# A change to a kernel

A Trainium2 kernel in raw Bass. Each change is traced through the code before it is run; then its result is given, and at the end why.

## The inputs

From the reference program:

~~~python
kernel_name = 'mk_gps_d4_gnn_r32_4ba3d9'
~~~

The reference program's inputs, by name, type and shape:

~~~text
x: float32 [3125, 256]
src: int32 [50000]
dst: int32 [50000]
edge_attr_128: float32 [50000, 128]
edge_type_2: int32 [50000]
L0_gnn_W1: float32 [256, 256]
L0_gnn_att_src1: float32 [4, 64]
L0_gnn_att_dst1: float32 [4, 64]
L0_gnn_b1: float32 [256]
L0_gnn_W2: float32 [256, 256]
L0_gnn_att_src2: float32 [4, 64]
L0_gnn_att_dst2: float32 [4, 64]
L0_gnn_b2: float32 [256]
L0_mix_Wq: float32 [256, 256]
L0_mix_bq: float32 [256]
L0_mix_Wk: float32 [256, 256]
L0_mix_bk: float32 [256]
L0_mix_Wv: float32 [256, 256]
L0_mix_bv: float32 [256]
L0_mix_Wfc: float32 [256, 256]
L0_mix_bfc: float32 [256]
L0_ffn_gate_w: float32 [256, 8]
L0_ffn_gate_b: float32 [8]
L0_ffn_W1: float32 [8, 256, 512]
L0_ffn_b1: float32 [8, 512]
L0_ffn_W2: float32 [8, 512, 256]
L0_ffn_b2: float32 [8, 256]
L1_gnn_W1: float32 [256, 256]
L1_gnn_W2: float32 [256, 256]
L1_mix_w_qkv: float32 [256, 768]
L1_mix_b_qkv: float32 [768]
L1_mix_kln_g: float32 [32]
L1_mix_kln_b: float32 [32]
L1_mix_vln_g: float32 [32]
L1_mix_vln_b: float32 [32]
L1_mix_w1: float32 [256, 256]
L1_mix_b1: float32 [256]
L1_mix_w2: float32 [256, 256]
L1_mix_b2: float32 [256]
L1_ffn_gate_w: float32 [256, 8]
L1_ffn_gate_b: float32 [8]
L1_ffn_w1: float32 [8, 256, 1024]
L1_ffn_b1: float32 [8, 1024]
L1_ffn_w2: float32 [8, 1024, 256]
L1_ffn_b2: float32 [8, 256]
L2_gnn_Wn: float32 [256, 256]
L2_gnn_bn: float32 [256]
L2_gnn_We: float32 [256, 128]
L2_gnn_be: float32 [256]
L2_gnn_attn: float32 [1, 1, 256]
L2_mix_W_qkv: float32 [256, 384]
L2_mix_W_out: float32 [128, 256]
L2_mix_b_out: float32 [256]
L2_ffn_gate_w: float32 [256, 16]
L2_ffn_gate_b: float32 [16]
L2_ffn_w1: float32 [16, 256, 512]
L2_ffn_b1: float32 [16, 512]
L2_ffn_w2: float32 [16, 512, 256]
L2_ffn_b2: float32 [16, 256]
L2_ffn_gamma: float32 [256]
L2_ffn_beta: float32 [256]
L3_gnn_Wk: float32 [2, 256, 256]
L3_gnn_Wq: float32 [2, 256, 256]
L3_gnn_Wv: float32 [2, 256, 256]
L3_gnn_Wa: float32 [2, 256, 256]
L3_gnn_Watt: float32 [2, 32, 2, 8, 8]
L3_gnn_Wmsg: float32 [2, 32, 2, 8, 8]
L3_gnn_pri: float32 [2, 32, 2]
L3_gnn_skip: float32 [2]
L3_mix_w_qkv: float32 [1536, 256]
L3_mix_w_out: float32 [256, 512]
L3_mix_b_out: float32 [256]
L3_ffn_router_w: float32 [8, 256]
L3_ffn_w1: float32 [8, 256, 256]
L3_ffn_b1: float32 [8, 256]
L3_ffn_w2: float32 [8, 256, 256]
L3_ffn_b2: float32 [8, 256]
~~~

## The kernel

This version passes the check below. Parts that the changes do not touch are left out, as marked.

~~~python
from contextlib import ExitStack
import concourse.bass as bass
from concourse import mybir
F32 = mybir.dt.float32
BF16 = mybir.dt.bfloat16
I32 = mybir.dt.int32
U32 = mybir.dt.uint32
ALU = mybir.AluOpType
ACT = mybir.ActivationFunctionType
AX = mybir.AxisListType
N, D, E = 3125, 256, 50000
P = 125
# ... lines 13 to 15 left out
TE = 416
# ... lines 17 to 29 left out
def later(i, n=2):
    return not isinstance(i, int) or i >= n
def piped(eng, count, stages, unroll=4):
    first = -(-(max(lag for lag, _ in stages) + unroll) // unroll) * unroll
    def step(i, u):
        for lag, body in stages:
            if not isinstance(i, int) or 0 <= i - lag < count:
# ... lines 37 to 66 left out
    def sb(self, name, shape, dt=F32):
        return self.ctx.enter_context(self.nc.sbuf_tensor(f"{self.name}_{name}", shape, dt))
    def psum(self, name, shape, dt=F32):
        return self.ctx.enter_context(self.nc.psum_tensor(f"{self.name}_{name}", shape, dt))
    def sem(self, name):
        self.sems.append(self.nc.alloc_semaphore(f"{self.name}_{name}"))
        return self.sems[-1]
# ... lines 74 to 99 left out
def sort_edges(core, keep):
# ... lines 101 to 121 left out
    with Phase(core, "prep") as keep2:
# ... lines 123 to 127 left out
        with Phase(core, "digits") as ph:
# ... lines 129 to 189 left out
            def _(act):
                for i in range(2):
                    act.wait_ge(turned, i + 1)
                    act.copy(rowsb[:, i, :, :], pt[:, :, :]).then_inc(rows_out, 1)
            @block.vector
            def _(v):
# ... lines 196 to 216 left out
                def score(g, b):
                    v.wait_ge(attr_in[b], 16 * (g // 2 + 1) if isinstance(g, int) else 8 * (g - b) + 16)
# ... lines 219 to 292 left out
        with Phase(core, "place") as ph:
# ... lines 294 to 302 left out
            stage = ph.sb("stage", [P, 4, G, 4], I32)
# ... lines 304 to 335 left out
            def _(v):
# ... lines 337 to 339 left out
                def hots(g, b):
                    v.wait_ge(rows_in[b % 2], 32 * (g // 2 + 1) if isinstance(g, int) else 16 * (g - b % 2 + 2))
                    if later(g, 4):
# ... lines 343 to 357 left out
                def run_on(j):
                    def body(g, b):
# ... lines 360 to 363 left out
                        if j or later(g, 1):
# ... lines 365 to 372 left out
                def place(g, b):
# ... lines 374 to 380 left out
                    if later(g, 4):
                        v.wait_ge(scat[b], G * 16 * (g // 4) if isinstance(g, int) else G * 4 * (g - b))
                    v.tensor_copy(pos[:, b, :], posf2[:, :])
                    v.tensor_copy(stage[:, b, :, :], rec[:, bass.ds(g * G, G), :])
# ... lines 385 to 388 left out
            def _(gp):
                def scatter(g, b):
                    gp.wait_ge(placed, g + 1)
                    gp.nop(nofuse=True)
                    for j in range(G):
                        gp.indirect_dma_start(recs, bass.IndirectOffsetOnAxis(ap=pos[:, b, j:j + 1].bitcast(U32), axis=0),
                                              stage[:, b, j, :], None).then_inc(scat[b], 16)
# ... lines 396 to 398 left out
    with Phase(core, "cols") as ph:
        R, J = 104, 4
# ... lines 401 to 458 left out
            for i, m in enumerate((row, first, loc)):
                for j in range(J):
                    mm = pe.transpose(pc[:, i, R * j:R * j + R], m[:, j, :], core.ident[0:R, 0:R])
            mm.then_inc(back, 1)
        @block.vector
        def _(v):
            v.memset(ends[:, :], -2.0)
            v.memset(fl[:, :, :], 0.0)
            v.wait_ge(loaded, 16)
            v.tensor_copy(dcol[:, :], rc[:, :, 1]).then_inc(cols, 1)
            v.tensor_copy(core.e_src[:, :], rc[:, :, 0])
            v.tensor_copy(core.e_srct[:, :], rc[:, :, 2])
            v.tensor_copy(core.e_ee[:, :], rc[:, :, 3].bitcast(F32))
            v.wait_ge(turned, 1)
            v.tensor_copy(drow[:, :, :], pt[:, :, :])
            v.drain()
            v.sem_inc(rows, 1)
            v.wait_ge(windows, 48)
            here, before, after = (win[:, i, :, :] for i in range(3))
            v.tensor_tensor(tl[:, 0, :], here[:, :, 0], before[:, :, 0], ALU.is_equal)
            v.tensor_scalar(tl[:, 2, :], here[:, :, 0], 0.0, None, ALU.is_ge)
            v.tensor_tensor(tl[:, 1, :], here[:, :, 127], before[:, :, 0], ALU.not_equal)
            v.tensor_scalar(loc[:, :, :], here, -62.0, 1.0 / P, ALU.add, ALU.mult)
            v.tensor_scalar(real[:, :, :], here, 0.0, None, ALU.is_ge)
            v.tensor_tensor(back_on[:, :, :], here, before[:, :, 0:1].to_broadcast([R, J, 128]), ALU.is_equal)
            v.tensor_tensor(first[:, :, :], here, before, ALU.not_equal)
            v.tensor_tensor(rst[:, 1, :, :], here, after, ALU.not_equal)
            v.drain()
            v.tensor_tensor(tl[:, 0, :], tl[:, 0, :], tl[:, 2, :], ALU.mult)
            v.tensor_scalar(row[:, :, :], loc[:, :, :], ROUND, -ROUND, ALU.add, ALU.add)
            v.tensor_scalar(rst[:, 0, :, :], first[:, :, :], -BIG, None, ALU.mult)
            v.tensor_scalar(rst[:, 1, :, :], rst[:, 1, :, :], -BIG, None, ALU.mult)
            v.drain()
            v.sem_inc(flagged, 1)
            v.tensor_tensor(first[:, :, :], first[:, :, :], real[:, :, :], ALU.mult)
            v.tensor_tensor(back_on[:, :, :], back_on[:, :, :], real[:, :, :], ALU.mult)
            v.scalar_tensor_tensor(out=loc[:, :, :], in0=row[:, :, :], scalar=-float(P), in1=here, op0=ALU.mult, op1=ALU.add)
            v.scalar_tensor_tensor(out=core.t_dst[:, :], in0=here[:, :, 0], scalar=1.0, in1=tl[:, 0, :], op0=ALU.add, op1=ALU.mult)
            v.drain()
            v.scalar_tensor_tensor(out=row[:, :, :], in0=loc[:, :, :], scalar=1.0, in1=real[:, :, :], op0=ALU.add, op1=ALU.mult)
            v.tensor_scalar(core.t_dst[:, :], core.t_dst[:, :], -1.0, None, ALU.add)
            v.drain()
            v.tensor_scalar(loc[:, :, :], row[:, :, :], -1.0, None, ALU.add)
            v.tensor_scalar(real[:, :, :], row[:, :, :], -1.0, float(P) + 1.0, ALU.mult, ALU.add)
            v.drain()
            v.tensor_tensor(real[:, :, :], real[:, :, :], back_on[:, :, :], ALU.mult)
            v.drain()
            v.tensor_tensor(row[:, :, :], loc[:, :, :], real[:, :, :], ALU.add)
            v.tensor_copy(loc16[:, :, :], loc[:, :, :])
            v.drain()
            v.sem_inc(made, 1)
            v.wait_ge(flags_in, 64)
            v.tensor_tensor(core.t_open[:, :], core.t_open[:, :], tl[:, 0, :], ALU.mult)
            for i in range(2):
                v.tensor_scalar(chain_r[:, 2, :, i], fl[:, i, :], -1.0, BIG, ALU.add, ALU.mult)
            v.memset(chain_r[:, 0, :, 0], 0.0)
            v.tensor_scalar(chain_r[:, 0, :, 1], fl[:, 1, :], -BIG, None, ALU.mult)
            v.tensor_scalar(chain_r[:, 1, :, 0], fl[:, 1, :], -BIG, None, ALU.mult)
            v.tensor_scalar(chain_r[:, 1, :, 1], nxt[:, :], -1.0, BIG, ALU.add, ALU.mult)
            v.drain()
            v.sem_inc(chained, 1)
            v.wait_ge(back, 1)
            v.tensor_copy(core.e_row[:, :], pc[:, 0, 0:TE])
            v.tensor_copy(core.e_first[:, :], pc[:, 1, 0:TE])
            v.tensor_copy(core.e_loc[:, :], pc[:, 2, 0:TE])
def blocks_of(core, engine, first, n):
    _, blks = core.nc.values_load_multi_w_load_instructions(
        core.e_blk[0:1, bass.ds(first, n)], engines=[engine], min_val=0, max_val=NT - 1,
        skip_runtime_bounds_check_because="sort_edges counts the blocks up, from 0 to at most NT - 1")
    return blks
def edge_pass(core, name, kind, H, CT, acc, refs, crow, table, idx, look=None):
    nc = core.nc
    NCH, R, HT = TE // CT, CT * H, CT // 2
    W = table.shape[1]
    F = D if kind == "hgt" else 0
    X = F + D
    WO = D + H + (H if kind == "gat" else 0)
    QT = 1 if kind == "ee" else CT // 4
    LT = BF16 if kind == "gat" else F32
    with Phase(core, name) as ph:
# ... lines 539 to 545 stand in the diff
        raw = ph.sb("raw", [128, 2, CT, H])
        x = ph.sb("x", [128, 2, CT, H])
        out = ph.psum("out", [P + 1, 4, 512])
        rows = ph.psum("rows", [R, 512])
        back = ph.psum("back", [128, 512])
        backv = back[:, 0:R].rearrange("p (t h) -> p t h", h=H)
        if kind != "ee":
            hot = ph.sb("hot", [128, 2, CT * 128], LT)
            found = ph.psum("found", [128, 2, 512])
        if kind == "gat":
            sums = ph.sb("sums", [128, CT, H])
            parts = ph.sb("parts", [P, NT, H, 3], BF16)
            left = ph.sb("left", [P, 2, NT, H])
        if kind == "ee":
            ex = ph.sb("ex", [128, 2, CT])
        s_ix, s_parts = ph.sem("ix"), ph.sem("parts")
        s_g = [ph.sem(f"g{b}") for b in range(4)]
        s_loc = [ph.sem(f"loc{b}") for b in range(2)]
        s_mask = [ph.sem(f"mask{b}") for b in range(2)]
        s_kept = [ph.sem(f"kept{b}") for b in range(2)]
        s_hot, s_found, s_prod, s_raw, s_rows, s_top, s_back, s_x, s_ex, s_msg, s_here, s_out, s_staged, s_added = (
            ph.sem(n) for n in ("hot", "found", "prod", "raw", "rows", "top", "back", "x", "ex", "msg", "here", "out", "staged", "added"))
        block = ph.block()
        def every(k, b, n, per):
            return per * (k // n + 1) if isinstance(k, int) else per // n * (k - b % n + n)
        @block.gpsimd
        def _(gp):
            def indices(k, b):
                gp.tensor_copy(ix[:, b, :], idx[:, bass.ds(k * CT, CT)]).then_inc(s_ix, 1)
            def gather(k, b):
                if later(k, 4):
                    gp.wait_ge(s_out, CT * (k - 3))
                gp.wait_ge(s_ix, k + 1)
                gp.nop(nofuse=True)
                for j in range(CT):
                    gp.indirect_dma_start(g[:, b % 4, j, 0:W], None, table,
                                          bass.IndirectOffsetOnAxis(ap=ix[:, b, j:j + 1].bitcast(U32), axis=0)).then_inc(s_g[b % 4], 16)
            piped(gp, NCH, [(0, indices), (1, gather)], 8)
        @block.sync
        def _(sp):
            def load_masks(k, b):
                if later(k):
                    sp.wait_ge(s_top, k - 1)
                    sp.nop(nofuse=True)
                for i in range(2):
                    sp.dma_start(masks[:, b % 2, i, :], core.resets[i, bass.ds(k * CT, CT), :].unsqueeze(1).to_broadcast([CT, H, 128])
                                 ).then_inc(s_mask[b % 2], 16)
            def load_locs(k, b):
                if later(k):
                    sp.wait_ge(s_found, k - 1)
                sp.dma_start(hot[:, b % 2, :], (core.locrow16 if kind == "gat" else core.locrow)[bass.ds(k * CT * 128, CT * 128)].partition_broadcast(128)).then_inc(s_loc[b % 2], 16)
# ... lines 597 to 603 stand in the diff
                sp.wait_ge(s_kept[h], 16 * NCH)
        @block.tensor
        def _(pe):
            def find(k, b):
                pe.wait_ge(s_hot, k + 1)
                if isinstance(k, int) and k == 0:
                    pe.wait_ge(s_parts, 1)
                if later(k):
                    pe.wait_ge(s_raw, k - 1)
                for j in range(CT):
                    if j % 4 == 0:
                        blks = blocks_of(core, mybir.EngineType.PE, k * CT + j, 4)
                    mm = pe.matmul(found[:, b % 2, j * 3 * H:(j + 1) * 3 * H], hot[0:P, b % 2, 128 * j:128 * j + 128],
                                   parts[:, bass.ds(blks[j % 4], 1), :, :].rearrange("p o h s -> p (o h s)"), start=True, stop=True)
                mm.then_inc(s_found, 1)
            def queries(k, b):
                pe.wait_ge(s_hot, k + 1)
                blks = blocks_of(core, mybir.EngineType.PE, k * CT, CT)
                if later(k, 1):
                    pe.wait_ge(s_prod, k)
                for h in range(2):
                    for j in range(HT):
                        mm = pe.matmul(found[:, h, j * D:j * D + D], hot[0:P, b % 2, 128 * (h * HT + j):128 * (h * HT + j) + 128],
                                       look[:, bass.ds(blks[h * HT + j], 1), :].rearrange("p o c -> p (o c)"), start=True, stop=True)
                mm.then_inc(s_found, 1)
            def turn(k, b):
                pe.wait_ge(s_raw, k + 1)
                if later(k, 1):
                    pe.wait_ge(s_top, k)
                pe.transpose(rows[:, 0:128], raw[:, b % 2, :, :].rearrange("p t h -> p (t h)"), core.ident[:, :]).then_inc(s_rows, 1)
            def turn_back(k, b):
                pe.wait_ge(s_top, k + 1)
                if later(k, 1):
                    pe.wait_ge(s_x, k)
                pe.nop(nofuse=True)
                pe.transpose(back[:, 0:R], top[:, b % 2, :], core.ident[0:R, 0:R]).then_inc(s_back, 1)
            def total(h):
                def body(k, b):
                    if h == 0:
                        pe.wait_ge(s_here, QT * (k + 1))
                        if kind != "ee":
                            pe.wait_ge(s_msg, QT * (k + 1))
                    for t in range(h * HT, h * HT + HT):
                        if later(k, 1) or t >= 4:
                            pe.wait_ge(s_staged, CT * k + t - 3)
                        pe.matmul(out[:, t % 4, 0:WO], here[:, b % 2, t, :], g[:, b, t, F:F + WO], start=True, stop=True).then_inc(s_out, 1)
                return body
            if kind == "ee":
                piped(pe, NCH, [(0, turn), (1, total(0)), (0, turn_back), (1, total(1))])
            elif kind == "gat":
                piped(pe, NCH, [(1, turn), (2, total(0)), (1, turn_back), (2, total(1)), (0, find)])
            else:
                piped(pe, NCH, [(2, total(0)), (2, total(1)), (1, turn), (0, queries), (1, turn_back)])
        @block.scalar
        def _(act):
            def one_hot(k, b):
                act.wait_ge(s_loc[b % 2], every(k, b, 2, 16))
                act.activation(hot[:, b % 2, :], hot[:, b % 2, :], ACT.Abs, bias=core.minusp[:, 0:1])
                act.drain()
                act.activation(hot[:, b % 2, :], hot[:, b % 2, :], ACT.Relu, bias=core.ones[:, 0:1], scale=-1.0).then_inc(s_hot, 1)
            def exponent(k, b):
                act.wait_ge(s_x, k + 1)
                to = ex[:, b % 2, :].unsqueeze(2) if kind == "ee" else g[:, b, :, X:X + H]
# ... lines 667 to 678 stand in the diff
            elif kind == "hgt":
                piped(act, NCH, [(3, take(0)), (3, take(1)), (2, exponent), (0, one_hot)])
            else:
                piped(act, NCH, [(1, take(0)), (0, exponent), (1, take(1))])
        @block.vector
        def _(v):
            if kind == "gat":
                v.tensor_copy(parts[:, :, :, 0], look)
                v.drain()
                v.tensor_tensor(left[:, 0, :, :], look, parts[:, :, :, 0], ALU.subtract)
                v.drain()
                v.tensor_copy(parts[:, :, :, 1], left[:, 0, :, :])
                v.drain()
                v.tensor_tensor(left[:, 1, :, :], left[:, 0, :, :], parts[:, :, :, 1], ALU.subtract)
                v.drain()
                v.tensor_copy(parts[:, :, :, 2], left[:, 1, :, :]).then_inc(s_parts, 1)
            v.memset(acc[:, :, 0:WO], 0.0)
            v.drain()
            def score(k, b):
                v.wait_ge(s_g[b], every(k, b, 4, 16 * CT))
                if later(k):
                    v.wait_ge(s_back, k - 1)
                    v.wait_ge(s_x, k - 1)
                r = raw[:, b % 2, :, :]
                if kind == "gat":
                    v.wait_ge(s_found, k + 1)
                    v.tensor_reduce(sums[:, :, :], found[:, b % 2, 0:3 * R].rearrange("p (t h s) -> p t h s", h=H, s=3), AX.X, ALU.add)
                    v.drain()
                    v.tensor_tensor(sums[:, :, :], sums[:, :, :], g[:, b, :, D:D + H], ALU.add)
                    v.drain()
                    v.scalar_tensor_tensor(out=r, in0=sums[:, :, :], scalar=0.2, in1=sums[:, :, :], op0=ALU.mult, op1=ALU.max).then_inc(s_raw, 1)
                elif kind == "ee":
                    e = g[:, b, :, D + 1:D + 2]
                    v.tensor_tensor(e, e, core.e_ee[:, bass.ds(k * CT, CT)].unsqueeze(2), ALU.add)
                    v.drain()
                    v.scalar_tensor_tensor(out=r, in0=e, scalar=0.01, in1=e, op0=ALU.mult, op1=ALU.max).then_inc(s_raw, 1)
                else:
                    v.wait_ge(s_found, k + 1)
                    kw = g[:, b, :, 0:D]
                    v.tensor_tensor(kw, kw, found[:, :, :].rearrange("p h (t c) -> p (h t) c", c=D), ALU.mult).then_inc(s_prod, 1)
                    v.drain()
                    v.tensor_reduce(r, g[:, b, :, 0:D].rearrange("p t (h d) -> p t h d", h=H), AX.X, ALU.add).then_inc(s_raw, 1)
            def scan(k, b):
                v.wait_ge(s_rows, k + 1)
                v.wait_ge(s_mask[b % 2], every(k, b, 2, 32))
                if later(k):
                    v.wait_ge(s_back, k - 1)
                v.tensor_tensor_scan(fwd[:, :], masks[:, b % 2, 0, :], rows[:, 0:128], -BIG, ALU.add, ALU.max)
            def scan_back(k, b):
                v.drain()
                v.tensor_tensor_scan(top[:, b % 2, ::-1], masks[:, b % 2, 1, ::-1], fwd[:, ::-1], -BIG, ALU.add, ALU.max).then_inc(s_top, 1)
            def edges_here(q):
                def body(k, b):
                    if q == 0 and later(k):
                        v.wait_ge(s_out, CT * (k - 1))
                    v.tensor_tensor(here[:, b % 2, 4 * q:4 * q + 4, :], core.iota[:, 0:P + 1].unsqueeze(1).to_broadcast([128, 4, P + 1]),
                                    core.e_row[:, bass.ds(k * CT + 4 * q, 4)].unsqueeze(2).to_broadcast([128, 4, P + 1]), ALU.is_equal
                                    ).then_inc(s_here, 1)
                return body
            def half_here(q):
                def body(k, b):
                    if q == 0 and later(k):
                        v.wait_ge(s_out, CT * (k - 1))
                    ins = v.tensor_tensor(here[:, b % 2, HT * q:HT * q + HT, :], core.iota[:, 0:P + 1].unsqueeze(1).to_broadcast([128, HT, P + 1]),
                                          core.e_row[:, bass.ds(k * CT + HT * q, HT)].unsqueeze(2).to_broadcast([128, HT, P + 1]), ALU.is_equal)
                    if q == 1:
                        ins.then_inc(s_here, 1)
                return body
            def weighed_here(q):
                def body(k, b):
                    if q == 0:
                        v.wait_ge(s_ex, k + 1)
                        if later(k):
                            v.wait_ge(s_out, CT * (k - 1))
                    for t in (2 * q, 2 * q + 1):
                        ins = v.tensor_scalar(here[:, b % 2, t, :], core.iota[:, 0:P + 1], core.e_row[:, bass.ds(k * CT + t, 1)], ex[:, b % 2, t:t + 1],
                                              ALU.is_equal, ALU.mult)
                    if q == 3:
                        ins.then_inc(s_here, 1)
                return body
            def less(k, b):
                v.wait_ge(s_back, k + 1)
                if later(k):
                    v.wait_ge(s_ex, k - 1)
                if kind == "gat":
                    v.tensor_tensor(g[:, b, :, D + H:WO], backv, core.e_first[:, bass.ds(k * CT, CT)].unsqueeze(2).to_broadcast([128, CT, H]), ALU.mult)
                v.tensor_tensor(x[:, b % 2, :, :], raw[:, b % 2, :, :], backv, ALU.subtract).then_inc(s_x, 1)
                v.tensor_copy(refs[:, :, bass.ds(k, 1)].rearrange("r s o -> r (s o)"), top[:, b % 2, 0:128:127])
            def weigh(q):
                def body(k, b):
                    if q == 0:
                        v.wait_ge(s_ex, k + 1)
                    m = g[:, b, 4 * q:4 * q + 4, F:X].rearrange("p g (h d) -> p g h d", h=H)
                    v.tensor_tensor(m, m, g[:, b, 4 * q:4 * q + 4, X:X + H].unsqueeze(3).to_broadcast([128, 4, H, D // H]), ALU.mult).then_inc(s_msg, 1)
                return body
            blks = [None] * CT
            def add(t):
                def body(k, b):
                    if t % HT == 0:
                        blks[t:t + HT] = blocks_of(core, mybir.EngineType.DVE, k * CT + t, HT)
                    v.wait_ge(s_staged, CT * k + t + 1)
# ... lines 780 to 786 stand in the diff
                piped(v, NCH, [now(score), add(4), now(scan), add(5), now(scan_back), add(6), now(edges_here(0)), add(7), now(edges_here(1)),
                               add(0), now(less), add(1), now(weigh(0)), add(2), now(weigh(1)), add(3)])
            elif kind == "ee":
                piped(v, NCH, [now(score), add(4), now(scan), add(5), now(scan_back), add(6), now(less), add(7), now(weighed_here(0)), add(0),
                               now(weighed_here(1)), add(1), now(weighed_here(2)), add(2), now(weighed_here(3)), add(3)])
            else:
                piped(v, NCH, [now(score), add(0), now(half_here(0)), now(scan), add(1), now(scan_back), add(2), now(half_here(1)), now(less), add(3), now(weigh(0))])
def edge_join(core, name, H, CT, acc, refs, crow, tops):
    NCH, R, J = TE // CT, CT * H, 4
    WA = D + 2 * H
    WC = WA + (H + 1 if tops else 0)
    with Phase(core, name) as ph:
        rule = ph.sb("rule", [H, 3, 2 * TE])
        vals = ph.sb("vals", [H, 2 * TE])
        fwd = ph.sb("fwd", [H, 2 * TE])
        ref = ph.sb("ref", [H, 2 * TE + 1])
        fac = ph.sb("fac", [H, 2 * TE + 1])
        part = ph.sb("part", [104, J, WC])
        at = ph.sb("at", [104, NT, J])
        hot = ph.sb("hot", [104, 2, J, P])
        off = ph.sb("off", [104, NT])
        keep = ph.sb("keep", [P, 2])
        p_sel = ph.psum("p_sel", [H, 2, 512])
        p_fac = ph.psum("p_fac", [104, 3, J, H])
        p_out = ph.psum("p_out", [P, 2, 512])
        loaded, parts_in, sel, scaled, fac_ready, turned, hot_s, out_s, joined = (
            ph.sem(n) for n in ("loaded", "parts_in", "sel", "scaled", "fac_ready", "turned", "hot", "outs", "joined"))
        block = ph.block()
        @block.sync
        def _(sp):
            for i in range(3):
                sp.dma_start(rule[:, i, :], core.chain[i, :].partition_broadcast(H)).then_inc(loaded, 16)
            for j in range(J):
                sp.dma_start(part[:, j, 0:D + H], crow[104 * j:104 * j + 104, :]).then_inc(parts_in, 16)
        @block.tensor
        def _(pe):
            for s in range(2):
                for j in range(CT):
                    mm = pe.matmul(p_sel[:, s, j * NCH:j * NCH + NCH], core.ident[0:R, j * H:j * H + H], refs[:, s, :], start=True, stop=True)
            mm.then_inc(sel, 1)
            pe.wait_ge(fac_ready, 1)
            for i, (m, o) in enumerate(((fac, 1), (fac, 0)) + (((ref, 0),) if tops else ())):
                for j in range(J):
                    mm = pe.matmul(p_fac[:, i, j, :], m[:, 208 * j + o:208 * j + o + 207:2], core.ident[0:H, 0:H], start=True, stop=True)
            mm.then_inc(turned, 1)
            for t in range(NT):
                pe.wait_ge(hot_s, t + 1)
                if t >= 2:
                    pe.wait_ge(joined, t - 1)
                for j in range(J):
                    mm = pe.matmul(p_out[:, t % 2, 0:WC], hot[:, t % 2, j, :], part[:, j, :], start=(j == 0), stop=(j == J - 1))
                mm.then_inc(out_s, 1)
        @block.scalar
        def _(act):
            act.wait_ge(scaled, 1)
            act.activation(fac[:, 1:], fwd[:, :], ACT.Exp).then_inc(fac_ready, 1)
        @block.vector
        def _(v):
            v.memset(fac[:, 0:1], 0.0)
            v.memset(ref[:, 0:1], 0.0)
            v.tensor_scalar(off[:, :], core.iota[0:104, 0:NT], -float(P), None, ALU.mult)
            v.drain()
            v.tensor_tensor(at[:, :, :], core.t_dst[:, :].unsqueeze(1).to_broadcast([104, NT, J]), off[:, :].unsqueeze(2).to_broadcast([104, NT, J]), ALU.add)
            v.wait_ge(loaded, 48)
            v.wait_ge(sel, 1)
            for s in range(2):
                def woven(a):
                    return a.rearrange("h (k j s) -> h s j k", j=CT, s=2)[:, s, :, :]
                v.tensor_tensor(woven(vals[:, :]), p_sel[:, s, 0:TE].rearrange("h (j k) -> h j k", j=CT), woven(rule[:, 2, :]), ALU.add)
            v.drain()
            v.tensor_tensor_scan(fwd[:, :], rule[:, 0, :], vals[:, :], -BIG, ALU.add, ALU.max)
            v.drain()
            v.tensor_tensor_scan(ref[:, 2 * TE:0:-1], rule[:, 1, ::-1], fwd[:, ::-1], -BIG, ALU.add, ALU.max)
            v.drain()
            v.tensor_tensor(fwd[:, :], vals[:, :], ref[:, 1:], ALU.subtract)
            v.drain()
            v.sem_inc(scaled, 1)
            v.wait_ge(turned, 1)
            v.wait_ge(parts_in, 64)
            for j in range(J):
# ... lines 867 to 900 left out
def edge_sums(core, name, acc, table, idx):
    nc = core.nc
    with Phase(core, name) as ph:
# ... lines 904 to 909 left out
        s_here, s_out, s_added = ph.sem("here"), ph.sem("out"), ph.sem("added")
        block = ph.block()
        @block.gpsimd
        def _(gp):
            def indices(i, b):
                gp.tensor_copy(ix[:, b, :], idx[:, bass.ds(i * EG, EG)]).then_inc(s_ix, 1)
            def gather(i, b):
                if later(i, 4):
# ... lines 918 to 925 left out
        def _(pe):
            def total(i, b):
                pe.wait_ge(s_here, i + 1)
                pe.wait_ge(s_g[b], 16 * EG * (i // 4 + 1) if isinstance(i, int) else 4 * EG * (i - b + 4))
                for j in range(EG):
                    if later(i, 1):
                        pe.wait_ge(s_added, EG * (i - 1) + j + 1)
# ... lines 933 to 935 left out
        def _(v):
            v.memset(acc[:, :, :], 0.0)
            v.drain()
            def edges_here(i, b):
                if later(i, 4):
# ... lines 941 to 945 left out
            def add_tile(j):
                def add(i, b):
                    if j == 0:
                        blks[:] = blocks_of(core, mybir.EngineType.DVE, i * EG, EG)
                    slot = acc[:, bass.ds(blks[j], 1), :].rearrange("p o c -> p (o c)")
                    v.wait_ge(s_out, EG * i + j + 1)
                    if j or later(i, 1):
                        v.wait_ge(s_added, EG * i + j)
                    v.tensor_tensor(slot, slot, out[:, j, 0:D], ALU.add).then_inc(s_added, 1)
# ... lines 955 to 1047 left out
def project(core, name, src, w, M, use, bias=None, table=None):
    mode, dst = use
    cuts = [(c, min(c + 512, M)) for c in range(0, M, 512)]
    with Phase(core, name) as ph:
# ... lines 1052 to 1062 left out
        def _(pe):
            def turn(t, b):
                pe.wait_ge(s_rows, t + 1)
                if later(t):
# ... lines 1067 to 1070 left out
            def multiply(t, b):
                pe.wait_ge(s_xt, t + 1)
                if later(t):
# ... lines 1074 to 1080 left out
        def _(act):
            def lay(t, b):
                act.wait_ge(s_turn, t + 1)
                if later(t, 4):
                    act.wait_ge(s_mm, t - 3)
                act.copy(xt[:, b, :, :], ptv[:, b % 2, :, :]).then_inc(s_xt, 1)
            each(act, NT, lay, 4, peel=True)
        @block.vector
        def _(v):
            def stage(t, b):
                if later(t, 4):
# ... lines 1092 to 1096 left out
            def take(t, b):
                v.wait_ge(s_mm, t + 1)
                if mode == "pass" and later(t, 4):
                    v.wait_ge(s_stored[b], 4 * (t - b) if not isinstance(t, int) else 16 * (t // 4))
                if mode == "copy" and bias is None:
# ... lines 1102 to 1116 left out
            piped(v, NT, [(0, stage), (3, take)])
# ... lines 1118 to 1158 left out
    H = C // n
# ... lines 1160 to 1176 left out
def gat(core, name, src, g, W, att_src, att_dst, b):
    H, CT = 4, 8
    ins = core.ins
    th, crow = core.dram(f"{name}_th", (N, D + H)), core.dram(f"{name}_crow", (TE, D + H))
    with Phase(core, name) as ph:
# ... lines 1182 to 1185 left out
        with Phase(core, f"{name}_w") as pw:
# ... lines 1187 to 1189 left out
            project(core, f"{name}_h", src, w, D + 2 * H, ("copy", g), table=th)
        edge_pass(core, f"{name}_ep", "gat", H, CT, acc, refs, crow, th, core.e_src, look=g[:, :, D + H:D + 2 * H])
        edge_join(core, f"{name}_ej", H, CT, acc, refs, crow, True)
# ... lines 1193 to 1233 left out
def gram(core, name, kv, K, left, right, out, sums=None):
    C = K // 128
    W = kv.shape[2]
    with Phase(core, name) as ph:
# ... lines 1238 to 1243 left out
        def _(pe):
            def product(t, b):
                pe.wait_ge(s_st, t + 1)
                first, end = isinstance(t, int) and t == 0, isinstance(t, int) and t == NT - 1
# ... lines 1248 to 1256 left out
        def _(v):
            def take(t, b):
                if later(t, 4):
# ... lines 1260 to 1339 left out
def linear_mix(core, name, src, dst, mode, K, W, scale, kv_w, q_t, out_w, kv_b=None, q_b=None, out_b=None, prepare=None, sums=False):
    C = K // 128
    with Phase(core, name) as ph:
        a = ph.sb("a", [128, 2, D])
        cvec = ph.sb("cvec", [P, D])
        with Phase(core, f"{name}_kvs") as pk:
# ... lines 1346 to 1364 left out
            with Phase(core, f"{name}_kv") as pv:
                kv = pv.sb("kv", [P, NT, 2 * K])
                with Phase(core, f"{name}_w") as pw:
                    w = weights(core, pw, "w", 2 * K, kv_w)
                    b = rowvec(core, pw, "b", 2 * K, *kv_b, parts=P) if kv_b is not None else None
                    project(core, f"{name}_project", src, w, 2 * K, ("copy", kv), bias=b)
# ... lines 1371 to 1396 left out
def moe(core, name, x, out, TOP, NE, F, gate_w, gate_b, w1, b1, w2, b2, func, weigh, capacity=None):
# ... lines 1398 to 1403 left out
    with Phase(core, name) as ph:
# ... lines 1405 to 1408 left out
        with Phase(core, f"{name}_route") as pr:
# ... lines 1410 to 1415 left out
            before = pr.sb("before", [P, NT + 1, NE])
# ... lines 1417 to 1419 left out
            kept = pr.sb("kept", [P, NT, TOP])
# ... lines 1421 to 1428 left out
            with Phase(core, f"{name}_gate") as pg:
                gw = weights(core, pg, "gw", NE, gate_w)
                gb = rowvec(core, pg, "gb", NE, gate_b, parts=P) if gate_b is not None else None
                project(core, f"{name}_logits", x, gw, NE, ("copy", lg), bias=gb)
# ... lines 1433 to 1489 left out
            with Phase(core, f"{name}_rank") as pk:
# ... lines 1491 to 1507 left out
                def _(v):
# ... lines 1509 to 1517 left out
                    if capacity is not None:
# ... lines 1519 to 1522 left out
                        v.tensor_scalar(kept[:, :, :], col[:, :, :], float(capacity), None, ALU.is_lt)
                        v.drain()
                        v.tensor_tensor(w8[:, :, :], w8[:, :, :], kept[:, :, :], ALU.mult)
# ... lines 1526 to 1556 left out
        with Phase(core, f"{name}_experts") as pe_:
# ... lines 1558 to 1576 left out
            def _(sp):
                def load(t, b):
                    if later(t, 4):
# ... lines 1580 to 1585 left out
            def w_in(eng, t, b):
                eng.wait_ge(s_w[b], 48 * (t // 4 + 1) if isinstance(t, int) else 12 * (t - b + 4))
            @block.gpsimd
            def _(gp):
                def gather(t, b):
                    if later(t, 4):
# ... lines 1592 to 1597 left out
            def _(pe):
                def turn(t, b):
                    pe.wait_ge(s_x[b], 16 * (t // 4 + 1) if isinstance(t, int) else 4 * (t - b + 4))
                    if later(t):
# ... lines 1602 to 1605 left out
                def up(t, b):
                    w_in(pe, t, b)
                    pe.wait_ge(s_xt, t + 1)
                    if later(t):
# ... lines 1610 to 1615 left out
                def down(t, b):
                    pe.wait_ge(s_ht, t + 1)
                    if later(t):
# ... lines 1619 to 1624 left out
            def _(v):
                def lay(t, b):
                    v.wait_ge(s_turn, t + 1)
                    if later(t):
                        v.wait_ge(s_up, t - 1)
                    v.tensor_copy(xt[:, b % 2, :, :].rearrange("p k c -> p (k c)"), px[:, b % 2, 0:256]).then_inc(s_xt, 1)
                def result(t, b):
                    v.wait_ge(s_down, t + 1)
                    if later(t, 4):
                        v.wait_ge(s_o[b], 4 * (t - b) if not isinstance(t, int) else 16 * (t // 4))
# ... lines 1635 to 1640 left out
            def _(act):
                act.dma_start(b2s[:, :, :].rearrange("p e c -> p (e c)"), b2.rearrange("e c -> (e c)").partition_broadcast(128)).then_inc(s_b2, 16)
                def middle(t, b):
                    act.wait_ge(s_up, t + 1)
                    w_in(act, t, b)
                    if later(t):
# ... lines 1647 to 1657 left out
        with Phase(core, f"{name}_combine") as pc:
# ... lines 1659 to 1664 left out
            def _(gp):
                def gather(t, b):
                    if later(t, 4):
# ... lines 1668 to 1674 left out
            def _(v):
                def add(t, b):
                    v.wait_ge(s_in[b], 16 * TOP * (t // 4 + 1) if isinstance(t, int) else 4 * TOP * (t - b + 4))
# ... lines 1678 to 1711 left out
def layer1(core, x, xn):
# ... lines 1713 to 1715 left out
    with Phase(core, "l1") as ph:
        g = ph.sb("g", [P, NT, D])
        with Phase(core, "l1_w") as pw:
            w = weights(core, pw, "w", D, ins["L1_gnn_W2T"])
            project(core, "l1_rows", xn, w, D, ("copy", g), table=table)
# ... lines 1721 to 1727 left out
        with Phase(core, "l1_gain") as pg:
# ... lines 1729 to 1737 left out
            linear_mix(core, "l1_mix", xn, g, "copy", D, 32, 1.0 / N, ins["L1_mix_kv"], ins["L1_mix_WqT"], None,
# ... lines 1739 to 1741 left out
        with Phase(core, "l1_h") as ph2:
# ... lines 1743 to 1747 left out
            project(core, "l1_up", g, w, D, ("copy", h), bias=b1)
# ... lines 1749 to 1774 left out
def layer2(core, x, xn):
    ins = core.ins
    normalize(core, "l2_norm", x, xn)
    CT = 8
    table, crow = core.dram("l2_table", (N, D + 2)), core.dram("l2_crow", (TE, D + 1))
    with Phase(core, "l2") as ph:
# ... lines 1781 to 1783 left out
        with Phase(core, "l2_w") as pw:
# ... lines 1785 to 1793 left out
            project(core, "l2_rows", xn, w, D + 2, ("copy", acc), bias=b, table=table)
        edge_pass(core, "l2_ep", "ee", 1, CT, acc, refs, crow, table, core.e_src)
        edge_join(core, "l2_ej", 1, CT, acc, refs, crow, False)
# ... lines 1797 to 1819 left out
def hgt(core, name, l, src, dst):
    ins = core.ins
    H, CT = 32, 4
    table, crow = core.dram(f"{name}_tkm", (N, 2, 2 * D)), core.dram(f"{name}_crow", (TE, D + H))
    with Phase(core, name) as ph:
# ... lines 1825 to 1867 left out
        with Phase(core, f"{name}_edges") as pe:
# ... lines 1869 to 1871 left out
            with Phase(core, f"{name}_q") as pq:
                q = pq.sb("q", [P, NT, D])
                with Phase(core, f"{name}_qw") as pw:
                    w = weights(core, pw, "w", D, ins["L3_gnn_Wq"][l])
                    project(core, f"{name}_qp", src, w, D, ("copy", q))
                edge_pass(core, f"{name}_ep", "hgt", H, CT, acc, refs, crow, table.rearrange("n t c -> (n t) c"), core.e_srct, look=q)
            edge_join(core, f"{name}_ej", H, CT, acc, refs, crow, False)
# ... lines 1879 to 1894 left out
def layer3(core, x, xn):
    ins = core.ins
    normalize(core, "l3_norm", x, xn)
    with Phase(core, "l3") as ph:
        kept = core.dram("l3_x", (N, D))
        move(core, "l3_keep", [(nodes(kept), x[:, :, :])])
# ... lines 1901 to 1904 left out
        move(core, "l3_back", [(g[:, :, :], nodes(kept))])
# ... lines 1906 to 1928 left out
def lay_out(i):
# ... lines 1930 to 1945 left out
    put["L1_mix_kv_b"], put["L1_mix_q_b"] = b[256:].copy(), b[:256].copy()
# ... lines 1947 to 1975 left out
~~~

## The check

Each version is built for the chip and then run in the instruction-level simulator with its race detector on. The run must end, and the outputs must be finite and agree with the reference within bounds. A version can fail by a data race, a semaphore race, a deadlock, NaN or inf, wrong values, a read of memory that it has not written, or a refusal by the build. The simulator fills memory that was never written with NaN and refuses most reads of bytes that still belong to an earlier tile.

## Change 1, to the kernel above

~~~diff
--- before.py
+++ after.py
@@ -539,7 +539,7 @@
         ix = ph.sb("ix", [128, 8, CT], I32)
         g = ph.sb("g", [128, 4, CT, max(F + WO, W)])
         here = ph.sb("here", [128, 2, CT, P + 1])
-        stage = ph.sb("stage", [P + 1, CT, WO])
+        stage = ph.sb("stage", [P + 1, 2, CT, WO])
         masks = ph.sb("masks", [R, 2, 2, 128])
         fwd = ph.sb("fwd", [R, 128])
         top = ph.sb("top", [R, 2, 128])
@@ -597,7 +597,7 @@
             def keep(h):
                 def body(k, b):
                     sp.wait_ge(s_staged, CT * k + HT * (h + 1))
-                    sp.dma_start(crow[bass.ds(k * CT + h * HT, HT), :].unsqueeze(0), stage[P:P + 1, h * HT:h * HT + HT, 0:D + H]).then_inc(s_kept[h], 16)
+                    sp.dma_start(crow[bass.ds(k * CT + h * HT, HT), :].unsqueeze(0), stage[P:P + 1, b % 2, h * HT:h * HT + HT, 0:D + H]).then_inc(s_kept[h], 16)
                 return body
             piped(sp, NCH, ([(0, load_locs)] if kind != "ee" else []) + [(0, load_masks), (3, keep(0)), (3, keep(1))])
             for h in range(2):
@@ -667,12 +667,12 @@
                 act.activation(to, x[:, b % 2, :, :], ACT.Exp).then_inc(s_ex, 1)
             def take(h):
                 def body(k, b):
-                    if later(k, 1):
-                        act.wait_ge(s_kept[h], 16 * k)
-                        act.wait_ge(s_added, CT * (k - 1) + HT * (h + 1))
+                    if later(k):
+                        act.wait_ge(s_kept[h], 16 * (k - 1))
+                        act.wait_ge(s_added, CT * (k - 2) + HT * (h + 1))
                     for t in range(h * HT, h * HT + HT):
                         act.wait_ge(s_out, CT * k + t + 1)
-                        act.copy(stage[:, t, :], out[:, t % 4, 0:WO]).then_inc(s_staged, 1)
+                        act.copy(stage[:, b % 2, t, :], out[:, t % 4, 0:WO]).then_inc(s_staged, 1)
                 return body
             if kind == "gat":
                 piped(act, NCH, [(3, take(0)), (2, exponent), (3, take(1)), (0, one_hot)])
@@ -780,7 +780,7 @@
                     if t or later(k, 1):
                         v.wait_ge(s_added, CT * k + t)
                     slot = acc[:, bass.ds(blks[t], 1), 0:WO].rearrange("p o c -> p (o c)")
-                    v.tensor_tensor(slot, slot, stage[0:P, t, :], ALU.add).then_inc(s_added, 1)
+                    v.tensor_tensor(slot, slot, stage[0:P, b % 2, t, :], ALU.add).then_inc(s_added, 1)
                 return (2 if t >= HT and kind != "hgt" else 1), body
             now = lambda body: (0, body)
             if kind == "gat":
~~~

### Trace

1. The hunks, in order.
- Hunk 1: the SBUF tensor `stage` grows from `[P + 1, CT, WO]` to `[P + 1, 2, CT, WO]`, fp32.
- Hunk 2: the `keep(h)` DMA on SP reads `stage[P:P + 1, b % 2, ...]` into `crow`; `s_staged` and `s_kept[h]` keep their counts.
- Hunk 3: `take(h)` on ScalarE is guarded by `later(k)` (k >= 2) and waits for `s_kept[h] >= 16 * (k - 1)` and `s_added >= CT * (k - 2) + HT * (h + 1)`; the copy writes `stage[:, b % 2, t, :]` from PSUM `out[:, t % 4, 0:WO]`.
- Hunk 4: `add(t)` on VectorE reads `stage[0:P, b % 2, t, :]`.

2. Does `b % 2` name the same slot on three engines? The body of `piped` is left out. The printed helper `every(k, b, n, per)` returns `per // n * (k - b % n + n)` for a register k and `per * (k // n + 1)` for an integer k; these agree only when `b % n == k % n`. So b follows the body's own k, whatever the lag, and the slot is k % 2 in `take`, `keep` and `add` alike.

3. Who writes each slot before its first read? `take` writes (k % 2, t) and increments `s_staged` once per copy, so copy (k, t) brings it to CT·k + t + 1. `add(t)` has `v.wait_ge(s_staged, CT * k + t + 1)`. `keep(h)` waits for `CT * k + HT * (h + 1)`. With CT = 8, k = 1, h = 0 that is 12, the copies t = 0..3 of chunk 1 into slot 1. The PSUM page states that the ScalarE queue is strict FIFO, and `s_staged` has this one incrementing engine. Both slots are written over 126 partitions and WO columns before either reader starts.

4. Can `take` overwrite a slot the DMA still reads? Chunk k reuses the slot of chunk k − 2. Needed: `keep(h)` of k − 2 done, that is k − 1 DMAs, 16·(k − 1). At k = 2 the wait is 16; at k = 51 (gat, NCH = 52) it is 800. The number is right if the value identifies the DMAs, which step 6 tests.

5. Can it overwrite a slot VectorE still reads? Add (k, t) waits `s_added >= CT * k + t`, so adds run in (k, t) order; the increment brings it to CT·k + t + 1. For k = 2, h = 0, CT = 8 the wait is 4: adds t = 0..3 of chunk 0. For h = 1 it is 8. For hgt (CT = 4, HT = 2), k = 103, h = 1: 4·101 + 4 = 408, all adds through chunk 101. One engine increments by 1, so `act.wait_ge(s_added, CT * (k - 2) + HT * (h + 1))` closes this hazard.

6. Which increments can meet `act.wait_ge(s_kept[h], 16 * (k - 1))`? There is one semaphore per half h, not per slot.
- Before the change, `keep(h)` of chunk k waited on `s_staged` from `take(h)` of chunk k, which had waited for `16 * k`, all earlier DMAs of that half. At most one DMA per `s_kept[h]` was in flight, and a waiter at 16·k could see only DMAs 0..k − 1.
- After the change, `take(h)` at k = 0 and k = 1 has no wait on `s_kept`. SP runs `keep(0)` of chunk 0 at `s_staged >= 4` and `keep(0)` of chunk 1 at `s_staged >= 12`. Between them SP waits only on `s_staged`, `s_top` and `s_found`; its only wait on `s_kept` is the final `16 * NCH`.
- So DMA 0 and DMA 1 both add 16 to `s_kept[0]` with nothing ordering the completion of DMA 0 before the issue of DMA 1.
- `take(0)` at k = 2 waits for 16. DMA 1 does not depend on `take` of chunk 2, so either DMA, or parts of both, can supply those 16.

7. Does the shared SP queue order the two completions? The Trainium skill, DMA: Bandwidth & Descriptors, states that completion is not FIFO per issuing engine, that on HWDGE the sequencer posts the share of unused engines at once without waiting for data, and that with two DMAs in flight on one semaphore the later one's early increments can fill the count; it asks for one semaphore per in-flight slot. These DMAs read a single partition and four or two rows, so few engines may be used and much of each 16 can arrive at issue. Two such issues can pass 16 with neither transfer finished.

8. An indirect ordering? `take` at k = 2 also waits on `s_added` and `s_out`. VectorE and TensorE have no wait on `s_kept` in the printed lines. No chain carries DMA 0's increment of `s_kept[0]` to ScalarE. The same holds on a middle trip: at k = 10 the wait is 144, DMAs 0..7 are known done from the wait at k = 9 only if that one was sound, and DMAs 8 and 9 compete for the last 16. The ambiguous wait comes before the copy into `stage[125, 0, 0:4]` in ScalarE's stream.

9. Deadlock? Each new wait value is smaller than the one it replaces and is dropped at k = 1, so no cycle is added. The final `sp.wait_ge(s_kept[h], 16 * NCH)` still matches NCH DMAs per half.

10. Space. The growth per partition is CT·WO·4 bytes: gat 8·264·4 = 8,448; ee 8·257·4 = 8,224; hgt 4·288·4 = 4,608. For hgt the pass holds g 4·4·544·4 = 34,816, here 4,032, stage 9,216, hot 4,096, masks 2,048 and smaller tiles, about 58 KB, beside `q` at 25,600 (NT = 25 from N / P). The allocations of `acc`, `refs` and the outer phases are left out, so the total cannot be formed. PSUM is untouched.

11. Operands. ScalarE copies PSUM to SBUF, VectorE reads two SBUF inputs starting at partition 0, and the DMA source keeps its partition in dim 0 with later steps inside the row. The PSUM `out` banks remain guarded by `pe.wait_ge(s_staged, CT * k + t - 3)`, whose count per copy is unchanged.

12. Weighing. Slots, first writes and the `s_added` wait are sound. The fault is `s_kept[h]` shared by two slots: from k = 2 in the first `edge_pass`, the wait can be met by increments of different DMAs. This is structural, present from the issue of DMA 1. A data race on partition 125 of `stage` could follow only after that wait, so it ranks second. A space refusal would come earlier but is not shown by the printed lines. The forecast is a semaphore race on `s_kept`.

Verdict before the run: it fails with a semaphore race (chance of passing: 14 in 100).

### Result

The version failed with a semaphore race.

~~~text
SemaphoreRace: Activation (I-4954) waits for semaphore $171 l0_gat1_ep_kept0 >= 16, which can be met by SP (I-3332) (incremented it to 16) and also by SP (I-3342) (incremented it to 32): on hardware the wait may pass after either.
~~~

## Trying a fix

Step 6 found it: at k = 2 the Activation wait for `l0_gat1_ep_kept0` >= 16 can be met by SP I-3332 (to 16) or I-3342 (to 32), the chunk 0 and chunk 1 `keep(0)` DMAs. A repair must count each slot of each half separately.

~~~diff
--- before.py
+++ after.py
@@ -563,5 +563,5 @@
         s_loc = [ph.sem(f"loc{b}") for b in range(2)]
         s_mask = [ph.sem(f"mask{b}") for b in range(2)]
-        s_kept = [ph.sem(f"kept{b}") for b in range(2)]
+        s_kept = [ph.sem(f"kept{b}") for b in range(4)]
         s_hot, s_found, s_prod, s_raw, s_rows, s_top, s_back, s_x, s_ex, s_msg, s_here, s_out, s_staged, s_added = (
             ph.sem(n) for n in ("hot", "found", "prod", "raw", "rows", "top", "back", "x", "ex", "msg", "here", "out", "staged", "added"))
@@ -598,9 +598,9 @@
                 def body(k, b):
                     sp.wait_ge(s_staged, CT * k + HT * (h + 1))
-                    sp.dma_start(crow[bass.ds(k * CT + h * HT, HT), :].unsqueeze(0), stage[P:P + 1, b % 2, h * HT:h * HT + HT, 0:D + H]).then_inc(s_kept[h], 16)
+                    sp.dma_start(crow[bass.ds(k * CT + h * HT, HT), :].unsqueeze(0), stage[P:P + 1, b % 2, h * HT:h * HT + HT, 0:D + H]).then_inc(s_kept[2 * h + b % 2], 16)
                 return body
             piped(sp, NCH, ([(0, load_locs)] if kind != "ee" else []) + [(0, load_masks), (3, keep(0)), (3, keep(1))])
-            for h in range(2):
-                sp.wait_ge(s_kept[h], 16 * NCH)
+            for h in range(4):
+                sp.wait_ge(s_kept[h], 8 * NCH)
         @block.tensor
         def _(pe):
@@ -669,5 +669,5 @@
                 def body(k, b):
                     if later(k):
-                        act.wait_ge(s_kept[h], 16 * (k - 1))
+                        act.wait_ge(s_kept[2 * h + b % 2], every(k - 2, b, 2, 16))
                         act.wait_ge(s_added, CT * (k - 2) + HT * (h + 1))
                     for t in range(h * HT, h * HT + HT):
~~~

Chunk k waits for 16 * (k // 2) on its own slot, or 8 * (k - b % 2) with a register k: exactly the DMAs through chunk k - 2. The slot's next DMA follows `take` of chunk k through `s_staged`, so only one is in flight per semaphore. NCH is 52 or 104, so each semaphore ends at 8 * NCH. Two more semaphores per pass and a hidden second fault remain the risks; both look small. Chance of passing: 87 in 100.

The patched version passed the check.

The run confirms the patched version in the simulator; it was not run on a chip. The patch cures the fault and gives up nothing: both slots stay, and one DMA per half and slot can be in flight. The word "must" is too strong in the sentence "A repair must count each slot of each half separately". A wait by SP for the half's earlier DMAs before each issue would also order the increments, at the cost of that overlap.

## Why change 1 failed

The rule that decides the case is from the Trainium skill, DMA: Bandwidth & Descriptors: where a wait counts only some of the DMAs that can be in flight on its semaphore, one semaphore per in-flight slot, because completion is not FIFO per issuing engine. Before the change, `act.wait_ge(s_kept[h], 16 * k)` stood in front of the copies that release `keep(h)` of chunk k, so one DMA per semaphore was in flight. On a chip the wait can pass early, and in the `ee` pass the copy can then overwrite partition 125 of `stage` while the DMA reads it (not run).

The trace in hindsight. The forecast was right. Steps 6 and 7 decided it and hold. One sentence is false: step 3 ends by saying that both slots are written before either reader starts, but `add(0)` of chunk 0 starts at `s_staged >= 1`; what holds is that each part of a slot is written before it is read. Step 2 inferred b from `every` because the body of `piped` is left out; the patched version uses the same `b % 2` and passes. Step 10 left the space total open; the failing version was built and ran with the larger `stage`, which settles it. Step 7's "few engines may be used" follows the same page's rule that the engine count divides the slowest dimension of size above 1; neither run shows the count. A data race on partition 125 of `stage` would depend on the same wait; the patched version closes it with the per-slot counter.

To carry over. When a buffer drained by DMA gains a second slot and the writer's wait is loosened by one trip, count how many DMAs can be in flight on the completion semaphore at that wait. If the wait counts only some of them and they are to stay in flight together, give each slot its own semaphore.
